# How the Pool engine carries its semaphore waits ahead of the indirect gathers and scatters of the expert passes

A Trainium2 kernel in raw Bass, reviewed for correctness before it was run.

## The reference

~~~python
import numpy as np
import jax
import jax.numpy as jnp
def _softmax(x, axis=-1):
    return jax.nn.softmax(x, axis=axis)
def _gelu(x):
    return jax.nn.gelu(x, approximate=True)
def _silu(x):
    return jax.nn.silu(x)
def _sigmoid(x):
    return jax.nn.sigmoid(x)
def _layernorm(x, axis=-1, eps=1e-05):
    m = jnp.mean(x, axis=axis, keepdims=True)
    v = jnp.var(x, axis=axis, keepdims=True)
    return (x - m) / jnp.sqrt(v + eps)
def _scatter_add(tgt, idx, src, axis=0):
    return tgt.at[idx].add(src)
def _segment_sum(src, seg, n):
    return jax.ops.segment_sum(src, seg, n)
kernel_name = 'mk_macaron_d1_jaxref_r8_9f1245'
def setup_inputs(seed: int=0):
    np.random.seed(seed)
    _w = jnp.asarray
    def _L0_attn_setup():
        import jax, jax.numpy as jnp
        import numpy as np
        NUM_HEADS = 8
        CHUNK = 64
        def _retention(q, k, v):
            B, Hn, L, DK = q.shape
            DV = v.shape[-1]
            C = CHUNK
            N = L // C
            dt = q.dtype
            gamma = (1.0 - jnp.exp2(-5.0 - jnp.arange(Hn, dtype=jnp.float32))).astype(dt)
            q = q * DK ** (-0.5)
            idx = jnp.arange(C)
            diff = idx[:, None] - idx[None, :]
            D = jnp.where(diff >= 0, gamma[:, None, None] ** diff, 0.0).astype(dt)
            decay_q = (gamma[:, None] ** (idx[None, :] + 1)).astype(dt)
            decay_k = (gamma[:, None] ** (C - 1 - idx[None, :])).astype(dt)
            decay_s = (gamma ** C).astype(dt)
            def to_chunks(x):
                return jnp.moveaxis(x.reshape(B, Hn, N, C, -1), 2, 0)
            qs, ks, vs = map(to_chunks, (q, k, v))
            def step(S, x):
                qc, kc, vc = x
                attn = jnp.einsum('bhid,bhjd->bhij', qc, kc) * D
                o_intra = jnp.einsum('bhij,bhje->bhie', attn, vc)
                o_inter = jnp.einsum('bhid,bhde->bhie', qc * decay_q[None, :, :, None], S)
                S_new = decay_s[None, :, None, None] * S + jnp.einsum('bhjd,bhje->bhde', kc * decay_k[None, :, :, None], vc)
                return (S_new, o_intra + o_inter)
            S0 = jnp.zeros((B, Hn, DK, DV), dt)
            _, o = jax.lax.scan(step, S0, (qs, ks, vs))
            return jnp.moveaxis(o, 0, 2).reshape(B, Hn, L, DV)
        def _xavier(key, fan_in, fan_out, gain=2 ** (-2.5)):
            limit = gain * np.sqrt(6.0 / (fan_in + fan_out))
            return jax.random.uniform(key, (fan_in, fan_out), jnp.float32, -limit, limit)
        key = jax.random.key(seed)
        k0, k1, k2, k3, k4 = jax.random.split(key, 5)
        B, L, D = (2, 512, 128)
        return {'hidden_states': jax.random.normal(k0, (B, L, D), jnp.float32), 'rel_pos': jnp.zeros((1,), jnp.float32), 'Wq': _xavier(k1, D, D), 'Wk': _xavier(k2, D, D), 'Wv': _xavier(k3, D, D), 'Wo': _xavier(k4, D, D)}
    _L0_attn_in = _L0_attn_setup()
    def _L0_ffn_setup():
        import jax, jax.numpy as jnp
        import numpy as np
        D_MODEL = 128
        D_FF = 512
        NUM_EXPERTS = 8
        TOP_K = 2
        BATCH = 4
        SEQ = 256
        key = jax.random.key(seed)
        ks = jax.random.split(key, 8)
        s = 0.02
        x = jax.random.normal(ks[0], (BATCH, SEQ, D_MODEL), dtype=jnp.float32)
        router_w = jax.random.normal(ks[1], (D_MODEL, NUM_EXPERTS), dtype=jnp.float32) * s
        router_b = jnp.zeros((NUM_EXPERTS,), dtype=jnp.float32)
        W1 = jax.random.normal(ks[2], (NUM_EXPERTS, D_MODEL, D_FF), dtype=jnp.float32) * s
        b1 = jnp.zeros((NUM_EXPERTS, D_FF), dtype=jnp.float32)
        W2 = jax.random.normal(ks[3], (NUM_EXPERTS, D_FF, D_MODEL), dtype=jnp.float32) * s
        b2 = jnp.zeros((NUM_EXPERTS, D_MODEL), dtype=jnp.float32)
        return {'x': x, 'router_w': router_w, 'router_b': router_b, 'W1': W1, 'b1': b1, 'W2': W2, 'b2': b2}
    _L0_ffn_in = _L0_ffn_setup()
    _d = {'L0_attn_hidden_states': _L0_attn_in['hidden_states'], 'L0_attn_rel_pos': _L0_attn_in['rel_pos'], 'L0_attn_Wq': _L0_attn_in['Wq'], 'L0_attn_Wk': _L0_attn_in['Wk'], 'L0_attn_Wv': _L0_attn_in['Wv'], 'L0_attn_Wo': _L0_attn_in['Wo'], 'L0_ffn_router_w': _L0_ffn_in['router_w'], 'L0_ffn_router_b': _L0_ffn_in['router_b'], 'L0_ffn_W1': _L0_ffn_in['W1'], 'L0_ffn_b1': _L0_ffn_in['b1'], 'L0_ffn_W2': _L0_ffn_in['W2'], 'L0_ffn_b2': _L0_ffn_in['b2']}
    _x0 = _d['L0_attn_hidden_states']
    _d['L0_attn_hidden_states'] = jax.random.normal(jax.random.fold_in(jax.random.key(seed), 1), (16, 256, 128), dtype=_x0.dtype)
    del _x0
    return _d
def reference(L0_attn_hidden_states, L0_attn_rel_pos, L0_attn_Wq, L0_attn_Wk, L0_attn_Wv, L0_attn_Wo, L0_ffn_router_w, L0_ffn_router_b, L0_ffn_W1, L0_ffn_b1, L0_ffn_W2, L0_ffn_b2):
    def _L0_attn_ref(hidden_states, rel_pos, Wq, Wk, Wv, Wo):
        import jax, jax.numpy as jnp
        import numpy as np
        NUM_HEADS = 8
        CHUNK = 64
        def _retention(q, k, v):
            B, Hn, L, DK = q.shape
            DV = v.shape[-1]
            C = CHUNK
            N = L // C
            dt = q.dtype
            gamma = (1.0 - jnp.exp2(-5.0 - jnp.arange(Hn, dtype=jnp.float32))).astype(dt)
            q = q * DK ** (-0.5)
            idx = jnp.arange(C)
            diff = idx[:, None] - idx[None, :]
            D = jnp.where(diff >= 0, gamma[:, None, None] ** diff, 0.0).astype(dt)
            decay_q = (gamma[:, None] ** (idx[None, :] + 1)).astype(dt)
            decay_k = (gamma[:, None] ** (C - 1 - idx[None, :])).astype(dt)
            decay_s = (gamma ** C).astype(dt)
            def to_chunks(x):
                return jnp.moveaxis(x.reshape(B, Hn, N, C, -1), 2, 0)
            qs, ks, vs = map(to_chunks, (q, k, v))
            def step(S, x):
                qc, kc, vc = x
                attn = jnp.einsum('bhid,bhjd->bhij', qc, kc) * D
                o_intra = jnp.einsum('bhij,bhje->bhie', attn, vc)
                o_inter = jnp.einsum('bhid,bhde->bhie', qc * decay_q[None, :, :, None], S)
                S_new = decay_s[None, :, None, None] * S + jnp.einsum('bhjd,bhje->bhde', kc * decay_k[None, :, :, None], vc)
                return (S_new, o_intra + o_inter)
            S0 = jnp.zeros((B, Hn, DK, DV), dt)
            _, o = jax.lax.scan(step, S0, (qs, ks, vs))
            return jnp.moveaxis(o, 0, 2).reshape(B, Hn, L, DV)
        def _xavier(key, fan_in, fan_out, gain=2 ** (-2.5)):
            limit = gain * np.sqrt(6.0 / (fan_in + fan_out))
            return jax.random.uniform(key, (fan_in, fan_out), jnp.float32, -limit, limit)
        B, L, Dm = hidden_states.shape
        Hd = Dm // NUM_HEADS
        q = (hidden_states @ Wq).reshape(B, L, NUM_HEADS, Hd).transpose(0, 2, 1, 3)
        k = (hidden_states @ Wk).reshape(B, L, NUM_HEADS, Hd).transpose(0, 2, 1, 3)
        v = (hidden_states @ Wv).reshape(B, L, NUM_HEADS, Hd).transpose(0, 2, 1, 3)
        o = _retention(q, k, v)
        o = o.transpose(0, 2, 1, 3).reshape(B, L, Dm)
        return o @ Wo
    def _L0_ffn_ref(x, router_w, router_b, W1, b1, W2, b2):
        import jax, jax.numpy as jnp
        import numpy as np
        D_MODEL = 128
        D_FF = 512
        NUM_EXPERTS = 8
        TOP_K = 2
        BATCH = 4
        SEQ = 256
        logits = jnp.einsum('bsd,de->bse', x, router_w) + router_b
        topk_scores, topk_idx = jax.lax.top_k(logits, TOP_K)
        topk_gates = jax.nn.softmax(topk_scores, axis=-1)
        onehot = jax.nn.one_hot(topk_idx, NUM_EXPERTS, dtype=x.dtype)
        combine = jnp.einsum('bsk,bske->bse', topk_gates, onehot)
        combine_e = jnp.moveaxis(combine, -1, 0)
        def expert_step(acc, params):
            w1, bb1, w2, bb2, c = params
            h = jax.nn.relu(jnp.einsum('bsd,df->bsf', x, w1) + bb1)
            y = jnp.einsum('bsf,fd->bsd', h, w2) + bb2
            return (acc + y * c[..., None], None)
        out, _ = jax.lax.scan(expert_step, jnp.zeros_like(x), (W1, b1, W2, b2, combine_e))
        return out
    x = L0_attn_hidden_states
    x = x + 0.5 * _L0_ffn_ref(_layernorm(x, axis=-1), L0_ffn_router_w, L0_ffn_router_b, L0_ffn_W1, L0_ffn_b1, L0_ffn_W2, L0_ffn_b2)
    x = x + _L0_attn_ref(_layernorm(x, axis=-1), L0_attn_rel_pos, L0_attn_Wq, L0_attn_Wk, L0_attn_Wv, L0_attn_Wo)
    x = x + 0.5 * _L0_ffn_ref(_layernorm(x, axis=-1), L0_ffn_router_w, L0_ffn_router_b, L0_ffn_W1, L0_ffn_b1, L0_ffn_W2, L0_ffn_b2)
    return x
_drawn_inputs = setup_inputs
def setup_inputs(seed=0):
    import zlib
    import numpy as np
    out = dict(_drawn_inputs(seed))
    spreads = {'L0_ffn_router_b': (0.0, 0.1), 'L0_ffn_b1': (0.0, 0.365), 'L0_ffn_b2': (0.0, 0.1)}
    factors = {'L0_attn_Wq': 4.192, 'L0_attn_Wk': 4.083, 'L0_attn_Wv': 4.175, 'L0_attn_Wo': 4.113}
    for name, (base, spread) in spreads.items():
        noise = np.random.default_rng([zlib.crc32(name.encode()), seed]).standard_normal(out[name].shape)
        drawn = base * np.exp(spread * noise) if base else spread * noise
        out[name] = jnp.asarray(drawn.astype(out[name].dtype))
    for name, factor in factors.items():
        out[name] = (out[name] * factor).astype(out[name].dtype)
    return out
~~~

## The kernel before

This version passed the check below.

Parts that the change does not touch are left out, as marked.

~~~python
from contextlib import ExitStack
import concourse.bass as bass
from concourse import mybir
FP32 = mybir.dt.float32
FP32R = mybir.dt.float32r
BF16 = mybir.dt.bfloat16
I32 = mybir.dt.int32
U32 = mybir.dt.uint32
ALU = mybir.AluOpType
ACT = mybir.ActivationFunctionType
AXX = mybir.AxisListType.X
SEQS, SEQ_LEN, D = 16, 256, 128
EXPERTS, FF = 8, 512
HEADS = 8
HEAD_DIM = D // HEADS
EPS = 1e-5
TILE = 128
ROWS = SEQS * SEQ_LEN
ROW_TILES = ROWS // TILE
PAIR = SEQ_LEN // TILE
PAIRS = ROW_TILES // PAIR
TOP_K = 2
PICKS = TOP_K * ROW_TILES
FF_CHUNKS = FF // TILE
SLOT_TILES = PICKS + EXPERTS - 1
EXPERT_STEP = FF + FF_CHUNKS
WEIGHT_LOADS = 2 * EXPERTS + 7
HOT = 8
FAR_BELOW = -3.0e38
AHEAD = 7
NOWHERE = float(1 << 20)
CONST_COLUMNS = {}
_at = 0
for _name, _width in (("identity", TILE), ("same_head", D), ("query_decay", TILE), ("key_decay", D),
                      ("before", TILE), ("column", TILE),
                      ("head_rows", HEADS), ("low_first", EXPERTS), ("pick_base", 1)):
    CONST_COLUMNS[_name] = (_at, _at + _width)
    _at += _width
CONST_WIDTH = _at
class Step:
    def __init__(self, c, turn=None, unroll=1):
        self.c, self.turn, self.unroll = c, turn, unroll
    @property
    def n(self):
        return self.c if self.turn is None else self.turn * self.unroll + self.c
    def after(self, k):
        return Step(self.c + k, self.turn, self.unroll)
    def within(self, count):
        return self.turn is not None or 0 <= self.c < count
    def slot(self, ring):
        return self.c % ring
    def round(self, ring):
        return self.c // ring if self.turn is None else self.turn * (self.unroll // ring) + self.c // ring
def wait_step(eng, sem, step, per=1):
    if step.turn is None and step.c < 0:
        return
    eng.wait_ge(sem, (step.n + 1) * per)
def wait_slot(eng, sems, step, per=16):
    if step.turn is None and step.c < 0:
        return
    ring = len(sems)
    eng.wait_ge(sems[step.slot(ring)], (step.round(ring) + 1) * per)
def run_steps(eng, count, unroll, lag, lead, body, group=None, tail=0):
    first = unroll + lag
    turns = max(0, (count - lead - tail - first) // unroll)
    for c in range(-lead, first):
        body(Step(c))
    if turns:
        with eng.Fori(0, turns) as turn:
            if group is not None:
                group(Step(first, turn, unroll))
            for c in range(first, first + unroll):
                body(Step(c, turn, unroll))
    for c in range(first + turns * unroll, count + lag):
        body(Step(c))
def build(nc, x_in, router_w, router_b, W1, b1, W2, b2, Wq, Wk, Wv, Wo, consts_in, score_decay_in, out):
    ctx = ExitStack()
    with ctx:
        def sb(name, shape, dt=FP32):
            return ctx.enter_context(nc.sbuf_tensor(name, shape, dt))
        def psum(name, width):
            return ctx.enter_context(nc.psum_tensor(name, [TILE, width], FP32))
        def sem(name):
            return ctx.enter_context(nc.semaphore(name))
        def sems(names, suffix):
            return {n: sem(f"{n}_{suffix}") for n in names.split()}
        def ring(name, count):
            return [sem(f"{name}_{i}") for i in range(count)]
        norm_rows = nc.dram_tensor("norm_rows", (ROWS, D), FP32, kind="Internal").ap()
        pick_rows = nc.dram_tensor("pick_rows", (TOP_K * ROWS, D), FP32, kind="Internal").ap()
        slot_rows = nc.dram_tensor("slot_rows", (SLOT_TILES * TILE, D), FP32, kind="Internal").ap()
        x = sb("x_rows", [TILE, ROW_TILES * D])
        consts = sb("consts", [TILE, CONST_WIDTH])
        const = {n: consts[:, a:b] for n, (a, b) in CONST_COLUMNS.items()}
        score_decay = sb("score_decay", [TILE, HEADS * TILE])
        w_q = sb("w_q", [D, D])
        w_kv = sb("w_kv", [D, 2 * D])
        w_o = sb("w_o", [D, D])
        w_router = sb("w_router", [D, TILE])
        bias_router = sb("bias_router", [TILE, EXPERTS])
        w1 = sb("w1", [D, EXPERTS * EXPERT_STEP])
        w2 = sb("w2", [TILE, EXPERTS * EXPERT_STEP])
        bias2 = sb("bias2", [TILE, EXPERTS * EXPERT_STEP])
        bias1_rows = sb("bias1_rows", [EXPERTS * FF_CHUNKS, TILE])
        before_bf = sb("before_bf", [TILE, TILE], BF16)
        ones_bf = sb("ones_bf", [TILE, TILE], BF16)
        ones_row = sb("ones_row", [TILE, EXPERTS * ROW_TILES])
        column_bf = sb("column_bf", [TILE, TILE], BF16)
        wait_carrier = sb("wait_carrier", [TILE, 1])
        stats = sb("stats", [TILE, 2, 2, PAIR, 6])
        moments = sb("moments", [TILE, 2, 2, PAIR, 2])
        var_eps = sb("var_eps", [TILE, 2, 2, PAIR])
        inv_var = sb("inv_var", [TILE, 2, 2, PAIR])
        inv_dev = sb("inv_dev", [TILE, 2, 2, PAIR])
        offset_dev = sb("offset_dev", [TILE, 2, 2, PAIR])
        norm = sb("norm", [TILE, 2, 2, PAIR * D])
        norm_first = sb("norm_first", [TILE, 4, PAIR * D])
        norm_t = sb("norm_t", [D, 2, 2, PAIR * TILE])
        logits = sb("logits", [TILE, ROW_TILES, EXPERTS])
        def per_expert(name, dt=FP32):
            return sb(name, [TILE, ROW_TILES, EXPERTS], dt)
        best = sb("best", [TILE, TOP_K, ROW_TILES])
        is_best = per_expert("is_best")
        ranked = per_expert("ranked")
        first_rank = sb("first_rank", [TILE, ROW_TILES])
        picks = sb("picks", [TILE, TOP_K, ROW_TILES, EXPERTS])
        pick = [picks[:, k, :, :] for k in range(TOP_K)]
        placed = sb("placed", [TILE, TOP_K, ROW_TILES, EXPERTS])
        other_logits = per_expert("other_logits")
        picked_bf = per_expert("picked_bf", BF16)
        counts = sb("counts", [TILE, EXPERTS, ROW_TILES])
        running = sb("running", [TILE, EXPERTS * ROW_TILES])
        total = sb("total", [TILE, EXPERTS + 1])
        padded_f = sb("padded_f", [TILE, EXPERTS])
        padded_i = sb("padded_i", [TILE, EXPERTS], I32)
        ends = sb("ends", [TILE, EXPERTS + 1])
        shift = sb("shift", [TILE, EXPERTS])
        place = per_expert("place")
        place_f = sb("place_f", [TILE, ROW_TILES, TOP_K])
        place_i = sb("place_i", [TILE, PICKS], I32)
        place_part_i = sb("place_part_i", [TILE, 2, PICKS], I32)
        place_low = sb("place_low", [TILE, PICKS])
        gap = sb("gap", [TILE, ROW_TILES])
        gap_exp = sb("gap_exp", [TILE, ROW_TILES])
        gap_sum = sb("gap_sum", [TILE, ROW_TILES])
        gate = sb("gate", [TILE, TOP_K, ROW_TILES])
        place_high_bf = sb("place_high_bf", [TILE, PICKS], BF16)
        V_STEP = TILE + HEAD_DIM
        v_or_hot = sb("v_or_hot", [TILE, 2 * PAIR * HEADS * V_STEP])
        hot_bf = v_or_hot[:, :].bitcast(BF16)
        low_hot = hot_bf[:, 0:2 * HOT * TILE].rearrange("p (u i n) -> p u i n", u=2, i=HOT)
        hot_bf = hot_bf[:, 2 * HOT * TILE:]
        high_hot = hot_bf[:, 0:2 * HOT * SLOT_TILES].rearrange("p (u i n) -> p u i n", u=2, i=HOT)
        hot_bf = hot_bf[:, 2 * HOT * SLOT_TILES:]
        high_value = hot_bf[:, 0:2 * HOT * 2 * SLOT_TILES].rearrange("p (u i v n) -> p u i v n", u=2, i=HOT, v=2)
        slot_row_f = sb("slot_row_f", [TILE, SLOT_TILES])
        slot_row_sum = sb("slot_row_sum", [TILE, SLOT_TILES])
        slot_row_i = sb("slot_row_i", [TILE, SLOT_TILES], I32)
        spare = sb("spare", [TILE, SLOT_TILES])
        slot_table = sb("slot_table", [TILE, SLOT_TILES + AHEAD, 2], U32)
        past_end = sb("past_end", [TILE, SLOT_TILES, EXPERTS - 1])
        tile_start = sb("tile_start", [TILE, SLOT_TILES])
        tile_expert_f = sb("tile_expert_f", [TILE, SLOT_TILES])
        expert_offset = sb("expert_offset", [TILE, SLOT_TILES], I32)
        row_index = sb("row_index", [TILE, 4 * 2], U32)
        got = sb("got", [TILE, 4, D])
        got_t = sb("got_t", [D, 2, TILE])
        w1_now = sb("w1_now", [D, 2, EXPERT_STEP])
        hidden_t = sb("hidden_t", [TILE, 2, FF])
        result = sb("result", [TILE, 4, D])
        back_index = sb("back_index", [TILE, 4 * PAIR * TOP_K], U32)
        back = sb("back", [TILE, 4, PAIR, TOP_K, D])
        def last_back(b, count):
            width = PAIR * TOP_K * D
            half = (w1, w2)[b // (PAIRS // 2)]
            b %= PAIRS // 2
            return half[:, b * width:(b + count) * width]
        q_high = sb("q_high", [D, 2, HEADS, SEQ_LEN], FP32R)
        q_low = sb("q_low", [D, 2, HEADS, SEQ_LEN], FP32R)
        q_t_high = sb("q_t_high", [D, SEQ_LEN], FP32R)
        q_t_low = sb("q_t_low", [D, 2, SEQ_LEN])
        k_high = sb("k_high", [D, 2, SEQ_LEN], FP32R)
        k_low = sb("k_low", [D, 2, SEQ_LEN], FP32R)
        q_later = sb("q_later", [D, 2, TILE])
        k_first = sb("k_first", [TILE, 2, D])
        v_blocks = v_or_hot[:, :].rearrange("p (u c s) -> p u c s", u=2, c=PAIR)
        state = sb("state", [D, 2, D])
        weights = sb("weights", [TILE, PAIR, HEADS * TILE])
        o_t = sb("o_t", [D, SEQ_LEN])
        def v_diagonal(u, c):
            return v_blocks[:, u, c, :].rearrange("p (h s) -> p h s", s=V_STEP)[:, :, 0:HEAD_DIM]
        bank01, bank23 = psum("bank01", 1024), psum("bank23", 1024)
        bank4, bank5, bank6, bank7 = (psum(f"bank{i}", 512) for i in range(4, 8))
        ps_scores = [bank01, bank23]
        ps_got_t = [bank01[:, 0:TILE], bank01[:, 512:512 + TILE]]
        ps_hidden_t = [bank4, bank5]
        ps_result = [bank6[:, 0:D], bank7[:, 0:D]]
        consts_loaded, router_loaded, weights_loaded = sem("consts_loaded"), sem("router_loaded"), sem("weights_loaded")
        x_loaded, x_rest_loaded = sem("x_loaded"), sem("x_rest_loaded")
        consts_ready, bias1_ps, bias1_ready = sem("consts_ready"), sem("bias1_ps"), sem("bias1_ready")
        router_zeroed, table_zeroed, v_zeroed = sem("router_zeroed"), sem("table_zeroed"), sem("v_zeroed")
        prep = [sems("stats_done moments_done var_ready inv_ready dev_ready offset_ready norm_ready norm_t_ps "
                     "norm_t_ready "
                     "logits_ps logits_ready", f"prep{f}") for f in range(2)]
        rows_stored = [ring(f"rows_stored_prep{f}", (4, 2)[f]) for f in range(2)]
        expert = [sems("index_copied got_t_ps got_t_ready w1_copied hidden_t_ps hidden_t_ready result_ps "
                       "result_ready", f"ffn{f}") for f in range(2)]
        route = [sems("chain picked ranks_ps gap_ready exp_ready high_ready column_ready base_ready low_ready "
                      "table_ps rows_ready experts_ready", f"route{f}") for f in range(2)]
        gathered = [ring(f"gathered_ffn{f}", 4) for f in range(2)]
        result_stored = [ring(f"result_stored_ffn{f}", 4) for f in range(2)]
        back_gathered, back_loaded = ring("back_gathered", 4), ring("back_loaded", PAIRS // 2)
        comb = [sems("index_copied first_added added", f"back{f}") for f in range(2)]
        att = sems("stats_done moments_done var_ready inv_ready dev_ready offset_ready norm_ready norm_t_ps "
                   "norm_t_ready qk_ps kv_ps q_t_high_ready q_t_low_ready k_high_ready k_ready q_high_ready q_low_ready kv_ready q_later_ready state_ps state_ready scores_ps0 scores_ps1 weights_ready0 "
                   "weights_ready1 o_ps o_ready proj_ps x_ready", "att")
        out_stored = sem("out_stored")
        SCORES_PS = [att["scores_ps0"], att["scores_ps1"]]
        WEIGHTS_READY = [att["weights_ready0"], att["weights_ready1"]]
        def norm_slot(s, which, b):
            return norm_first[:, b.slot(4), :] if s is prep[0] else norm[:, which, b.slot(2), :]
        def x_pair(step):
            return x[:, bass.ds(step.n * (PAIR * D), PAIR * D)]
        block = ctx.enter_context(nc.Block())
        @block.sync
        def _(sp):
            def rows_of(a, b):
                return x_in[a:b, :, :].rearrange("b (t p) d -> p (b t) d", p=TILE)
            sp.dma_start(x[:, 0:4 * PAIR * D].rearrange("p (t d) -> p t d", d=D), rows_of(0, 4)).then_inc(x_loaded, 16)
            sp.dma_start(x[:, 4 * PAIR * D:].rearrange("p (t d) -> p t d", d=D), rows_of(4, SEQS))\
              .then_inc(x_rest_loaded, 16)
            def store_norm(f, b, which):
                wait_step(sp, prep[f]["norm_ready"], b)
                sp.dma_start(norm_rows.rearrange("(p c) d -> p (c d)", p=TILE)[:, bass.ds(b.n * (PAIR * D), PAIR * D)],
                             norm_slot(prep[f], which, b)).then_inc(rows_stored[f][b.slot((4, 2)[f])], 16)
            def store_and_load(e):
                b = Step(e.c * 2, e.turn, e.unroll * 2)
                store_norm(0, b, 1)
                sp.dma_start(w1[:, bass.ds(e.n * EXPERT_STEP, FF)], W1[bass.ds(e.n, 1), :, :].rearrange("e p f -> p (e f)"))\
                  .then_inc(weights_loaded, 16)
                store_norm(0, b.after(1), 1)
                sp.dma_start(w2[:, bass.ds(e.n * EXPERT_STEP, FF)].rearrange("p (c d) -> p c d", d=D),
                             W2[bass.ds(e.n, 1), :, :].rearrange("e (c p) d -> p (e c) d", p=TILE))\
                  .then_inc(weights_loaded, 16)
            def store_result(f, j):
                wait_step(sp, expert[f]["result_ready"], j)
                sp.dma_start(slot_rows[bass.ds(j.n * TILE, TILE), :], result[:, j.slot(4), :])\
                  .then_inc(result_stored[f][j.slot(4)], 16)
            def load_back(i):
                width = 2 * PAIR * TOP_K * D
                sp.dma_start(last_back(2 * i, 2), pick_rows.rearrange("(p c) d -> p (c d)", p=TILE)
                             [:, i * width:(i + 1) * width]).then_inc(back_loaded[i], 16)
            def store_out(i):
                sp.wait_ge(comb[1]["added"], (2 * i + 2) * PAIR)
                sp.dma_start(out[2 * i:2 * i + 2, :, :].rearrange("b (t p) d -> p (b t) d", p=TILE),
                             x[:, 2 * i * PAIR * D:(2 * i + 2) * PAIR * D].rearrange("p (t d) -> p t d", d=D))\
                  .then_inc(out_stored, 16)
            run_steps(sp, EXPERTS, 2, 0, 0, store_and_load)
            sp.dma_start(bias1_rows[:, :], b1.rearrange("e (c p) -> (e c) p", p=TILE)).then_inc(weights_loaded, 16)
            sp.dma_start(bias2[:, :].rearrange("p (e f) -> p e f", e=EXPERTS)[:, :, 0:D],
                         b2.rearrange("e d -> (e d)").partition_broadcast(TILE)
                           .rearrange("p (e d) -> p e d", e=EXPERTS)).then_inc(weights_loaded, 16)
            for w, source in ((w_q[:, :], Wq), (w_kv[:, 0:D], Wk), (w_kv[:, D:2 * D], Wv), (w_o[:, :], Wo),
                              (score_decay[:, :], score_decay_in)):
                sp.dma_start(w, source).then_inc(weights_loaded, 16)
            run_steps(sp, SLOT_TILES, 4, 0, 0, lambda j: store_result(0, j))
            run_steps(sp, PAIRS, 2, 0, 0, lambda b: store_norm(1, b, 1))
            for s in range(4):
                sp.wait_ge(result_stored[1][s], len(range(s, SLOT_TILES, 4)) * 16)
            for i in range(PAIRS // 2):
                load_back(i)
            for i in range(PAIRS // 2):
                store_out(i)
            sp.wait_ge(out_stored, PAIRS // 2 * 16)
        @block.gpsimd
        def _(pool):
            nc.gpsimd.memset(slot_table[:, :, :].rearrange("p j c -> p (j c)"), 0).then_inc(table_zeroed, 1)
            def carry_wait(f):
                pool.wait_ge(route[f]["rows_ready"], 1)
            def gather_tile(f, j):
                n = j.slot(4) * 2
                nc.gpsimd.indirect_dma_start(
                    out=got[:, j.slot(4), :], out_offset=None, in_=norm_rows,
                    in_offset=bass.IndirectOffsetOnAxis(ap=row_index[:, n:n + 1], axis=0))\
                  .then_inc(gathered[f][j.slot(4)], 16)
            def gather_step(j):
                wait_step(pool, expert[0]["index_copied"], j)
                wait_step(pool, expert[0]["got_t_ps"], j.after(-4))
                carry_wait(0)
                gather_tile(0, j)
            def gather_scatter_step(j):
                done = j.after(-AHEAD)
                wait_step(pool, expert[1]["index_copied"], j)
                if j.within(SLOT_TILES):
                    wait_step(pool, expert[1]["got_t_ps"], j.after(-4))
                if done.within(SLOT_TILES):
                    wait_step(pool, expert[1]["result_ready"], done)
                carry_wait(1)
                if j.within(SLOT_TILES):
                    gather_tile(1, j)
                if done.within(SLOT_TILES):
                    n = j.slot(4) * 2 + 1
                    nc.gpsimd.indirect_dma_start(
                        out=pick_rows, out_offset=bass.IndirectOffsetOnAxis(ap=row_index[:, n:n + 1], axis=0),
                        in_=result[:, done.slot(4), :], in_offset=None, bounds_check=TOP_K * ROWS - 1,
                        oob_is_err=False).then_inc(result_stored[1][done.slot(4)], 16)
            def copy_back_index(b):
                u = b.slot(4)
                nc.gpsimd.tensor_copy(back_index[:, u * 4:u * 4 + 4],
                                      place_i[:, bass.ds(b.n * (PAIR * TOP_K), PAIR * TOP_K)].bitcast(U32))\
                  .then_inc(comb[0]["index_copied"], 1)
            def place_low_queries(b):
                u = b.slot(2)
                wait_step(pool, att["q_t_low_ready"], b)
                wait_step(pool, SCORES_PS[1], b.after(-2))
                for c in range(PAIR):
                    nc.gpsimd.tensor_tensor(q_low[:, u, :, c * TILE:(c + 1) * TILE],
                                            q_t_low[:, u, c * TILE:(c + 1) * TILE].unsqueeze(1)
                                            .to_broadcast([D, HEADS, TILE]),
                                            const["head_rows"].unsqueeze(2).to_broadcast([D, HEADS, TILE]), ALU.mult)\
                      .then_inc(att["q_low_ready"], 1)
            def gather_back(b):
                u = b.slot(4)
                wait_step(pool, comb[0]["index_copied"], b)
                wait_step(pool, comb[0]["added"], b.after(-4), PAIR)
                if b.after(1).within(PAIRS):
                    wait_slot(pool, back_gathered, b.after(1 - 4), 16 * 4)
                    copy_back_index(b.after(1))
                for t in range(PAIR):
                    for k in range(TOP_K):
                        n = u * 4 + t * TOP_K + k
                        nc.gpsimd.indirect_dma_start(
                            out=back[:, u, t, k, :], out_offset=None, in_=slot_rows,
                            in_offset=bass.IndirectOffsetOnAxis(ap=back_index[:, n:n + 1], axis=0))\
                          .then_inc(back_gathered[u], 16)
            def table_and_rows(f):
                pool.wait_ge(route[f]["rows_ready"], 1)
                for stored in rows_stored[f]:
                    pool.wait_ge(stored, PAIRS // len(rows_stored[f]) * 16)
            def column_numbers(f):
                def group(g):
                    u = g.slot(2)
                    wait_step(pool, route[f]["high_ready"], g)
                    wait_step(pool, route[f]["table_ps"], g.after(-2))
                    nc.gpsimd.tensor_tensor(high_value[:, u, :, 0, :], high_hot[:, u, :, :],
                                            column_bf[:, bass.ds(g.n * HOT, HOT)].unsqueeze(2)
                                            .to_broadcast([TILE, HOT, SLOT_TILES]), ALU.mult)\
                      .then_inc(route[f]["column_ready"], 1)
                run_steps(pool, PICKS // HOT, 2, 0, 0, group)
            column_numbers(0)
            table_and_rows(0)
            run_steps(pool, SLOT_TILES, 4, 0, 0, gather_step)
            nc.gpsimd.memset(v_or_hot[:, :], 0.0).then_inc(v_zeroed, 1)
            for s in range(4):
                pool.wait_ge(result_stored[0][s], len(range(s, SLOT_TILES, 4)) * 16)
            copy_back_index(Step(0))
            def middle(s):
                if s.after(1).within(PAIRS):
                    place_low_queries(s.after(1))
                if s.after(5).within(PAIRS):
                    gather_back(s.after(5))
            run_steps(pool, PAIRS, 4, 0, 5, middle, tail=1)
            column_numbers(1)
            table_and_rows(1)
            run_steps(pool, SLOT_TILES, 4, 8, 0, lambda j: gather_scatter_step(j)
                      if j.within(SLOT_TILES + AHEAD) else None)
        @block.scalar
        def _(act):
            act.dma_start(consts[:, :], consts_in).then_inc(consts_loaded, 16)
            act.dma_start(w_router[:, 0:EXPERTS], router_w).then_inc(router_loaded, 16)
            act.dma_start(bias_router[:, :], router_b.partition_broadcast(TILE)).then_inc(router_loaded, 16)
            def invert_deviation(s, b, which):
                u = b.slot(2)
                wait_step(act, s["inv_ready"], b)
                nc.scalar.activation(inv_dev[:, which, u, :], inv_var[:, which, u, :], ACT.Sqrt)\
                  .then_inc(s["dev_ready"], 1)
            def normalise(s, b, which, reader, stored=None):
                u = b.slot(2)
                wait_step(act, s["offset_ready"], b)
                last = b.after(-4 if s is prep[0] else -2)
                wait_step(act, reader, last)
                if stored is not None:
                    wait_slot(act, stored, last)
# ... lines 384 to 401 left out
            def exp_gap(f):
                act.wait_ge(route[f]["gap_ready"], 1)
                nc.scalar.activation(gap_exp[:, :], gap[:, :], ACT.Exp).then_inc(route[f]["exp_ready"], 1)
            def pick_bases(f):
                def group(g):
                    u = g.slot(2)
                    wait_step(act, route[f]["high_ready"], g)
                    wait_step(act, route[f]["table_ps"], g.after(-2))
                    nc.scalar.activation(high_value[:, u, :, 1, :], high_hot[:, u, :, :], ACT.Copy,
                                         scale=const["pick_base"]).then_inc(route[f]["base_ready"], 1)
                run_steps(act, PICKS // HOT, 2, 0, 0, group)
            def copy_got_t(f, j):
# ... lines 414 to 468 left out
        def _(dve):
            nc.vector.memset(w_router[:, EXPERTS:], 0.0).then_inc(router_zeroed, 1)
            nc.vector.memset(ones_bf[:, :], 1.0)
            nc.vector.memset(ones_row[:, :], 1.0)
            nc.vector.memset(total[:, 0:1], 0.0)
            nc.vector.memset(ends[:, 0:1], 0.0)
            dve.wait_ge(consts_loaded, 16)
            nc.vector.tensor_copy(before_bf[:, :], const["before"])
            nc.vector.tensor_copy(column_bf[:, :], const["column"])
            nc.vector.tensor_scalar(tile_start[:, :], const["column"][:, 0:SLOT_TILES], float(TILE), None, ALU.mult)\
              .then_inc(consts_ready, 1)
            def carry_wait():
                nc.vector.memset(wait_carrier[:, :], 0.0)
            def take_stats(s, b, which):
                u = b.slot(2)
                carry_wait()
                for t in range(PAIR):
                    last = nc.vector.bn_stats(stats[:, which, u, t, :], x[:, bass.ds((b.n * PAIR + t) * D, D)])
                last.then_inc(s["stats_done"], 1)
                wait_step(dve, s["stats_done"], b)
                carry_wait()
                for t in range(PAIR):
                    last = nc.vector.bn_aggr(moments[:, which, u, t, :], stats[:, which, u, t, :])
# ... lines 492 to 497 left out
            def scale_mean(s, b, which):
# ... lines 499 to 501 left out
                nc.vector.scalar_tensor_tensor(offset_dev[:, which, u, :], moments[:, which, u, :, 0], -1.0,
                                               inv_dev[:, which, u, :], ALU.mult, ALU.mult)\
                  .then_inc(s["offset_ready"], 1)
            def add_router_bias(s, b, ps):
# ... lines 506 to 521 left out
            def route_rows(f):
                r = route[f]
                done = [0]
                def link(ins):
# ... lines 526 to 532 left out
                for k in range(TOP_K):
                    link(nc.vector.tensor_reduce(best[:, k, :], scores[:, :, :], AXX, ALU.max))
                    link(nc.vector.tensor_tensor(is_best[:, :, :], scores[:, :, :], over_experts(best[:, k, :]),
                                                 ALU.is_equal))
                    link(nc.vector.tensor_tensor(ranked[:, :, :], is_best[:, :, :], rank, ALU.mult))
                    link(nc.vector.tensor_reduce(first_rank[:, :], ranked[:, :, :], AXX, ALU.max))
                    link(nc.vector.tensor_tensor(pick[k][:, :, :], over_experts(first_rank[:, :]), rank,
                                                 ALU.is_equal))
                    if k == 0:
                        link(nc.vector.scalar_tensor_tensor(other_logits[:, :, :], pick[0][:, :, :], FAR_BELOW,
                                                            logits[:, :, :], ALU.mult, ALU.add))
                        scores = other_logits
                nc.vector.tensor_tensor(picked_bf[:, :, :], pick[0][:, :, :], pick[1][:, :, :], ALU.add)\
# ... lines 546 to 549 left out
                link(nc.vector.tensor_copy(counts[:, :, :],
                                           bank4[:, 256:512].rearrange("p (t e) -> p e t", e=EXPERTS)))
                link(nc.vector.tensor_tensor_scan(running[:, :], ones_row[:, :],
                                                  counts[:, :, :].rearrange("p e t -> p (e t)"), 0.0,
                                                  ALU.mult, ALU.add))
                running_e = running[:, :].rearrange("p (e t) -> p e t", e=EXPERTS)
                nc.vector.tensor_copy(total[:, 1:EXPERTS + 1], running_e[:, :, ROW_TILES - 1])
# ... lines 557 to 560 left out
                link(nc.vector.tensor_copy(padded_f[:, :], padded_i[:, :]))
                link(nc.vector.tensor_tensor_scan(ends[:, 1:EXPERTS + 1], ones_row[:, 0:EXPERTS], padded_f[:, :],
                                                  0.0, ALU.mult, ALU.add))
                link(nc.vector.tensor_tensor(shift[:, :], ends[:, 0:EXPERTS], total[:, 0:EXPERTS], ALU.subtract))
                link(nc.vector.tensor_tensor(counts[:, :, :], counts[:, :, :],
# ... lines 566 to 570 left out
                link(nc.vector.tensor_tensor(placed[:, :, :, :].rearrange("p k t e -> p k (t e)"),
                                             picks[:, :, :, :].rearrange("p k t e -> p k (t e)"),
                                             place[:, :, :].rearrange("p t e -> p (t e)").unsqueeze(1)
                                             .to_broadcast([TILE, TOP_K, ROW_TILES * EXPERTS]), ALU.mult))
                link(nc.vector.tensor_reduce(place_f[:, :, :].rearrange("p t k -> p k t"), placed[:, :, :, :], AXX,
                                             ALU.add))
# ... lines 577 to 602 left out
                if f == 1:
                    link(nc.vector.tensor_scalar(spare[:, :], slot_row_sum[:, :], 0.0, NOWHERE, ALU.is_equal,
                                                 ALU.mult))
                    nc.vector.scalar_tensor_tensor(slot_table[:, AHEAD:, 1], slot_row_sum[:, :], -float(PICKS), spare[:, :],
                                                   ALU.add, ALU.add)
                nc.vector.tensor_scalar(slot_table[:, 0:SLOT_TILES, 0].bitcast(I32), slot_row_i[:, :],
                                        TOP_K.bit_length() - 1, None, ALU.logical_shift_right).then_inc(r["rows_ready"], 1)
                link(nc.vector.tensor_tensor(
                    past_end[:, :, :], tile_start[:, :].unsqueeze(2).to_broadcast([TILE, SLOT_TILES, EXPERTS - 1]),
                    ends[:, 1:EXPERTS].unsqueeze(1).to_broadcast([TILE, SLOT_TILES, EXPERTS - 1]), ALU.is_ge))
                link(nc.vector.tensor_reduce(tile_expert_f[:, :], past_end[:, :, :], AXX, ALU.add))
                nc.vector.tensor_scalar(expert_offset[:, :], tile_expert_f[:, :], float(EXPERT_STEP), None, ALU.mult)\
                  .then_inc(r["experts_ready"], 1)
                dve.wait_ge(r["exp_ready"], 1)
                link(nc.vector.tensor_scalar(gap_sum[:, :], gap_exp[:, :], 2.0, 2.0, ALU.mult, ALU.add))
                link(nc.vector.reciprocal(gate[:, 0, :], gap_sum[:, :]))
                link(nc.vector.tensor_tensor(gate[:, 1, :], gate[:, 0, :], gap_exp[:, :], ALU.mult))
            offsets = {}
            def load_offsets(first, count):
# ... lines 622 to 660 left out
            def add_pick(f, k, b):
# ... lines 662 to 667 left out
                for t in range(PAIR):
# ... lines 669 to 673 left out
                    nc.vector.scalar_tensor_tensor(row, got_back, gate[:, k, bass.ds(b.n * PAIR + t, 1)], row,
                                                   ALU.mult, ALU.add)\
                      .then_inc(comb[f]["added" if k else "first_added"], 1)
            def last_adds(s):
# ... lines 678 to 681 left out
            def weigh_scores(b, c):
                wait_step(dve, SCORES_PS[c], b)
                wait_step(dve, att["o_ps"], b.after(-1))
                nc.vector.tensor_tensor(weights[:, c, :], ps_scores[c][:, :], score_decay[:, :], ALU.mult)\
                  .then_inc(WEIGHTS_READY[c], 1)
            def copy_keys_values(b):
                u = b.slot(2)
                wait_step(dve, att["kv_ps"], b)
                wait_step(dve, att["o_ps"], b.after(-2))
                nc.vector.tensor_tensor(k_first[:, u, :], bank5[:, 0:D], const["key_decay"], ALU.mult)
                for c in range(PAIR):
                    last = nc.vector.tensor_copy(v_diagonal(u, c), bank5[:, D * (1 + c):D * (2 + c)]
                                                 .rearrange("p (h e) -> p h e", h=HEADS))
                last.then_inc(att["kv_ready"], 1)
            def split_queries_keys(b):
# ... lines 697 to 707 left out
                nc.vector.tensor_tensor(k_low[:, u, :], k_ps, k_high[:, u, :].bitcast(FP32), ALU.subtract)\
                  .then_inc(att["k_ready"], 1)
                nc.vector.tensor_tensor(q_later[:, u, :], bank4[:, TILE:SEQ_LEN], const["query_decay"], ALU.mult)\
                  .then_inc(att["q_later_ready"], 1)
            def mask_state(b):
                wait_step(dve, att["state_ps"], b)
                nc.vector.tensor_tensor(state[:, b.slot(2), :], bank5[:, 3 * D:4 * D], const["same_head"], ALU.mult)\
                  .then_inc(att["state_ready"], 1)
            def add_projection(b):
# ... lines 717 to 747 left out
            route_rows(0)
            dve.wait_ge(route[0]["experts_ready"], 1)
            dve.wait_ge(weights_loaded, 16 * WEIGHT_LOADS)
            dve.wait_ge(bias1_ps, 1)
# ... lines 752 to 759 left out
            route_rows(1)
            dve.wait_ge(route[1]["experts_ready"], 1)
            run_experts(1)
            for b in range(-1, PAIRS):
                last_adds(Step(b))
        @block.tensor
        def _(pe):
# ... lines 767 to 787 left out
            def route_rows(f):
                r = route[f]
                pe.wait_ge(r["picked"], 1)
                flat = picked_bf[:, :, :].rearrange("p t e -> p (t e)")
# ... lines 792 to 849 left out
            def run_experts(f):
                pe.wait_ge(route[f]["experts_ready"], 1)
                offsets.clear()
                run_steps(pe, SLOT_TILES, 4, 0, 3, lambda s: expert_step(f, s),
# ... lines 854 to 966 left out
def kernel(L0_attn_hidden_states, L0_attn_rel_pos, L0_attn_Wq, L0_attn_Wk, L0_attn_Wv, L0_attn_Wo,
# ... lines 968 to 980 left out
    ins = [nc.dram_tensor(n, a.shape, mybir.dt.from_np(a.dtype), kind="ExternalInput").ap()
           for n, a in arrays.items()]
    out = nc.dram_tensor("out_rows", (SEQS, SEQ_LEN, D), FP32, kind="ExternalOutput").ap()
# ... lines 984 to 986 left out
~~~

## The change

Each indirect DMA on the Pool queue follows several semaphore waits, and a cheap instruction placed in front takes those waits so that the DMA need not hold them. The change replaces a repeated wait on `rows_ready` with a one-element Pool multiply into a new scratch tensor, `pool_carrier`. This mirrors the carrier that the Vector engine already uses before its statistics instructions. Both expert passes use the same helper, which no longer needs the pass number.

~~~diff
--- before.py
+++ after.py
@@ -105,8 +105,9 @@
         before_bf = sb("before_bf", [TILE, TILE], BF16)
         ones_bf = sb("ones_bf", [TILE, TILE], BF16)
         ones_row = sb("ones_row", [TILE, EXPERTS * ROW_TILES])
         column_bf = sb("column_bf", [TILE, TILE], BF16)
+        pool_carrier = sb("pool_carrier", [1, 1])
         wait_carrier = sb("wait_carrier", [TILE, 1])
         stats = sb("stats", [TILE, 2, 2, PAIR, 6])
         moments = sb("moments", [TILE, 2, 2, PAIR, 2])
         var_eps = sb("var_eps", [TILE, 2, 2, PAIR])
@@ -274,10 +275,10 @@
             sp.wait_ge(out_stored, PAIRS // 2 * 16)
         @block.gpsimd
         def _(pool):
             nc.gpsimd.memset(slot_table[:, :, :].rearrange("p j c -> p (j c)"), 0).then_inc(table_zeroed, 1)
-            def carry_wait(f):
-                pool.wait_ge(route[f]["rows_ready"], 1)
+            def carry_wait():
+                nc.gpsimd.tensor_tensor(pool_carrier[:, :], ones_row[0:1, 0:1], ones_row[0:1, 0:1], ALU.mult)
             def gather_tile(f, j):
                 n = j.slot(4) * 2
                 nc.gpsimd.indirect_dma_start(
                     out=got[:, j.slot(4), :], out_offset=None, in_=norm_rows,
@@ -285,18 +286,18 @@
                   .then_inc(gathered[f][j.slot(4)], 16)
             def gather_step(j):
                 wait_step(pool, expert[0]["index_copied"], j)
                 wait_step(pool, expert[0]["got_t_ps"], j.after(-4))
-                carry_wait(0)
+                carry_wait()
                 gather_tile(0, j)
             def gather_scatter_step(j):
                 done = j.after(-AHEAD)
                 wait_step(pool, expert[1]["index_copied"], j)
                 if j.within(SLOT_TILES):
                     wait_step(pool, expert[1]["got_t_ps"], j.after(-4))
                 if done.within(SLOT_TILES):
                     wait_step(pool, expert[1]["result_ready"], done)
-                carry_wait(1)
+                carry_wait()
                 if j.within(SLOT_TILES):
                     gather_tile(1, j)
                 if done.within(SLOT_TILES):
                     n = j.slot(4) * 2 + 1
~~~

## The check

The check is the build for the chip, then a run in the instruction-level simulator with its race detector on. The run must end, and the outputs must be finite and agree with the reference within bounds. The ways it can end:

A. it passes
B. a data race: two accesses to the same memory (SBUF, PSUM or DRAM) that nothing orders, a PSUM bank conflict among them
C. a semaphore race: a wait that different increments can meet, or an increment or clear that is not ordered with a wait and can change what the wait sees
D. deadlock or hang: instructions wait on each other for ever, whether the build finds the cycle, the simulator stops, or the run times out
E. NaN or inf turns up in an output or on the way
F. wrong values: finite, but they differ from the reference by more than the check allows
G. a read of memory that was never written or still holds another tile's data, or an access out of bounds
H. the build refuses the kernel: no space, an operand or instruction that the hardware rules do not allow, or a check of the builder such as low-precision accumulation
I. the chip stops the program with an error

## The review, before the run

**Removed wait.** `carry_wait(f)` used to wait for `route[f]["rows_ready"]` to reach 1. `table_and_rows(f)` makes the same wait, plus the `rows_stored` waits, before each `run_steps(pool, SLOT_TILES, ...)`. No clear of that semaphore is shown, so every repeat was already satisfied. No ordering is lost, and `slot_table` and `norm_rows` stay covered.

**Waits that matter.** `index_copied`, `got_t_ps` at `j.after(-4)` and, in pass 1, `result_ready` at `done` all stand before the carrier. The carrier is a Pool engine instruction and the indirect DMA is generated by the Pool engine after it. If the last wait is attached to the multiply, the DMA is still queued behind it. The old code relied on the same program order: the scatter followed the gather with no wait of its own. `got` and `row_index` therefore keep their four-slot reuse guards. The scatter's read of `result` stays behind `result_ready`.

**Read of `ones_row`.** DVE fills all 128 partitions once with `nc.vector.memset(ones_row[:, :], 1.0)`, and no later write is shown. That memset has no increment, but it precedes `consts_ready` and, much later, the DVE instruction that raises `rows_ready`. Pool waits for `rows_ready` before its first carrier. The passing code uses the same pattern for `column_bf`: DVE writes it early and Pool reads it after only `high_ready`. Other readers of `ones_row`, such as the DVE scans, cause read against read only. The element is initialised and finite.

**Write of `pool_carrier`.** This place deserves the least trust. The 71 gather steps of pass 0 and the 78 steps of pass 1 (71 plus `AHEAD`) all write the same four bytes, and the instruction carries no increment. Waiting on `got_t_ps` of step j−4 says nothing formal about completion of the carriers of steps j−3 to j−1. Only Pool program order separates these writes.

The Trainium skill (GPSIMD Engine Reference) warns of a Pool instruction reading partitions that a different core wrote. Here nothing reads the scratch, and partition 0 always belongs to core 0, which takes its instructions in order. The writes cannot land in the wrong order in any way that matters. A detector that demands a semaphore between two writes of one engine would still object. The DVE `wait_carrier` is not full proof against that, since the `stats_done` wait separates the two carriers within one `take_stats`.

**Counts.** No increment is added or removed. Every producer still sees the same totals: `gathered`, `result_stored`, `index_copied`. The carrier waits on nothing new, so no new cycle can form.

**Space.** The listed SBUF tensors come to about 202,000 bytes per partition. The Trainium skill (SBUF — State Buffer) gives roughly 208 KiB usable, which is 212,992 bytes. A [1, 1] fp32 tensor adds 4 bytes, or a little more with padding, and fits. The shift of later tensors keeps fp32, int32 and bf16 operands aligned.

**Legality.** `tensor_tensor` with `ALU.mult` on fp32 inputs already appears on Pool in `place_low_queries`. All operands are in SBUF, start at partition 0 and are [1, 1]. Passing the same AP twice is only two reads. PSUM is not touched.

**Calls and loops.** Both call sites drop the argument, and the DVE helper of the same name lives in another function. The carrier uses no loop register, so it is the same in unrolled steps and in `Fori`.

**Numerics.** `pool_carrier` feeds nothing, so the outputs cannot change in value.

Chances: A 77%, B 14%, C 1%, D 2%, E 0.5%, F 1%, G 1.5%, H 2.5%, I 0.5%.

Forecast: A

## The result

The version failed with a data race.

~~~text
RaceCondition: Single-core race (core 0)
WRITE(pool_carrier) without proper synchronization with prior op WRITE(pool_carrier) which is Pool instruction #15, but this WRITE is only synchronized with Pool instructions through #14.
Prior Instruction I-323 :  PL TensorTensor wait:S[index_copied_ffn0]>=1 out=[dt.float32@pool_carrier_set:[[1, 1], [1, 1]]] in=[dt.float32@ones_row_set:[[256, 1], [1, 1]], dt.float32@ones_row_set:[[256, 1], [1, 1]]] op=AluOpType.mult 
Current Instruction I-328 :  PL TensorTensor wait:S[index_copied_ffn0]>=2 out=[dt.float32@pool_carrier_set:[[1, 1], [1, 1]]] in=[dt.float32@ones_row_set:[[256, 1], [1, 1]], dt.float32@ones_row_set:[[256, 1], [1, 1]]] op=AluOpType.mult 
~~~

## The repair

A later version passed the same check. Against the failing version:

~~~diff
--- before.py
+++ after.py
@@ -100,19 +100,19 @@
         bias_router = sb("bias_router", [TILE, EXPERTS])
         w1 = sb("w1", [D, EXPERTS * EXPERT_STEP])
         w2 = sb("w2", [TILE, EXPERTS * EXPERT_STEP])
         bias2 = sb("bias2", [TILE, EXPERTS * EXPERT_STEP])
         bias1_rows = sb("bias1_rows", [EXPERTS * FF_CHUNKS, TILE])
         before_bf = sb("before_bf", [TILE, TILE], BF16)
         ones_bf = sb("ones_bf", [TILE, TILE], BF16)
         ones_row = sb("ones_row", [TILE, EXPERTS * ROW_TILES])
         column_bf = sb("column_bf", [TILE, TILE], BF16)
-        pool_carrier = sb("pool_carrier", [1, 1])
+        pool_carrier = sb("pool_carrier", [1, 4])
         wait_carrier = sb("wait_carrier", [TILE, 1])
         stats = sb("stats", [TILE, 2, 2, PAIR, 6])
         moments = sb("moments", [TILE, 2, 2, PAIR, 2])
         var_eps = sb("var_eps", [TILE, 2, 2, PAIR])
         inv_var = sb("inv_var", [TILE, 2, 2, PAIR])
         inv_dev = sb("inv_dev", [TILE, 2, 2, PAIR])
         offset_dev = sb("offset_dev", [TILE, 2, 2, PAIR])
         norm = sb("norm", [TILE, 2, 2, PAIR * D])
         norm_first = sb("norm_first", [TILE, 4, PAIR * D])
@@ -198,19 +198,19 @@
         ps_result = [bank6[:, 0:D], bank7[:, 0:D]]
         consts_loaded, router_loaded, weights_loaded = sem("consts_loaded"), sem("router_loaded"), sem("weights_loaded")
         x_loaded, x_rest_loaded = sem("x_loaded"), sem("x_rest_loaded")
         consts_ready, bias1_ps, bias1_ready = sem("consts_ready"), sem("bias1_ps"), sem("bias1_ready")
         router_zeroed, table_zeroed, v_zeroed = sem("router_zeroed"), sem("table_zeroed"), sem("v_zeroed")
         prep = [sems("stats_done moments_done var_ready inv_ready dev_ready offset_ready norm_ready norm_t_ps "
                      "norm_t_ready "
                      "logits_ps logits_ready", f"prep{f}") for f in range(2)]
         rows_stored = [ring(f"rows_stored_prep{f}", (4, 2)[f]) for f in range(2)]
-        expert = [sems("index_copied got_t_ps got_t_ready w1_copied hidden_t_ps hidden_t_ready result_ps "
+        expert = [sems("index_copied carried got_t_ps got_t_ready w1_copied hidden_t_ps hidden_t_ready result_ps "
                        "result_ready", f"ffn{f}") for f in range(2)]
         route = [sems("chain picked ranks_ps gap_ready exp_ready high_ready column_ready base_ready low_ready "
                       "table_ps rows_ready experts_ready", f"route{f}") for f in range(2)]
         gathered = [ring(f"gathered_ffn{f}", 4) for f in range(2)]
         result_stored = [ring(f"result_stored_ffn{f}", 4) for f in range(2)]
         back_gathered, back_loaded = ring("back_gathered", 4), ring("back_loaded", PAIRS // 2)
         comb = [sems("index_copied first_added added", f"back{f}") for f in range(2)]
         att = sems("stats_done moments_done var_ready inv_ready dev_ready offset_ready norm_ready norm_t_ps "
                    "norm_t_ready qk_ps kv_ps q_t_high_ready q_t_low_ready k_high_ready k_ready q_high_ready q_low_ready kv_ready q_later_ready state_ps state_ready scores_ps0 scores_ps1 weights_ready0 "
@@ -270,39 +270,41 @@
                 sp.wait_ge(result_stored[1][s], len(range(s, SLOT_TILES, 4)) * 16)
             for i in range(PAIRS // 2):
                 load_back(i)
             for i in range(PAIRS // 2):
                 store_out(i)
             sp.wait_ge(out_stored, PAIRS // 2 * 16)
         @block.gpsimd
         def _(pool):
             nc.gpsimd.memset(slot_table[:, :, :].rearrange("p j c -> p (j c)"), 0).then_inc(table_zeroed, 1)
-            def carry_wait():
-                nc.gpsimd.tensor_tensor(pool_carrier[:, :], ones_row[0:1, 0:1], ones_row[0:1, 0:1], ALU.mult)
+            def carry_wait(f, j):
+                wait_step(pool, expert[f]["carried"], j.after(-4))
+                nc.gpsimd.tensor_tensor(pool_carrier[:, j.slot(4):j.slot(4) + 1], ones_row[0:1, 0:1],
+                                        ones_row[0:1, 0:1], ALU.mult).then_inc(expert[f]["carried"], 1)
             def gather_tile(f, j):
                 n = j.slot(4) * 2
                 nc.gpsimd.indirect_dma_start(
                     out=got[:, j.slot(4), :], out_offset=None, in_=norm_rows,
                     in_offset=bass.IndirectOffsetOnAxis(ap=row_index[:, n:n + 1], axis=0))\
                   .then_inc(gathered[f][j.slot(4)], 16)
             def gather_step(j):
                 wait_step(pool, expert[0]["index_copied"], j)
                 wait_step(pool, expert[0]["got_t_ps"], j.after(-4))
-                carry_wait()
+                carry_wait(0, j)
                 gather_tile(0, j)
             def gather_scatter_step(j):
                 done = j.after(-AHEAD)
                 wait_step(pool, expert[1]["index_copied"], j)
                 if j.within(SLOT_TILES):
                     wait_step(pool, expert[1]["got_t_ps"], j.after(-4))
                 if done.within(SLOT_TILES):
                     wait_step(pool, expert[1]["result_ready"], done)
-                carry_wait()
+                carry_wait(1, j)
                 if j.within(SLOT_TILES):
                     gather_tile(1, j)
                 if done.within(SLOT_TILES):
                     n = j.slot(4) * 2 + 1
                     nc.gpsimd.indirect_dma_start(
                         out=pick_rows, out_offset=bass.IndirectOffsetOnAxis(ap=row_index[:, n:n + 1], axis=0),
                         in_=result[:, done.slot(4), :], in_offset=None, bounds_check=TOP_K * ROWS - 1,
                         oob_is_err=False).then_inc(result_stored[1][done.slot(4)], 16)
             def copy_back_index(b):
~~~

## Which parts matter

Each of these was run through the same check:

- only the part of the repair at lines 109 to 109 (from `pool_carrier = sb("pool_carrier", [1, 1])`) of the failing version: was refused by the build ("AssertionError: tensor_tensor free size mismatch: AP[0] has 4 elements per partition, AP[1] has 1 elements per partition /   line 353, in _: run_steps(pool, SLOT_TILES, 4, 0, 0, gather_step) /   line 67, in run_steps: body(Step(c))")
- only the part of the repair at lines 207 to 207 (from `expert = [sems("index_copied got_t_ps got_t_ready w1_copied hidden_t_p`) of the failing version: failed with a data race, as before
- the repair without its part at lines 109 to 109 (from `pool_carrier = sb("pool_carrier", [1, 1])`) of the failing version: was refused by the build ("IndexError: slice (Some(1), Some(2), None) for dimension 1 is out of range [0, 1] for [1, 1] /   line 355, in _: run_steps(pool, SLOT_TILES, 4, 0, 0, gather_step) /   line 67, in run_steps: body(Step(c))")

## Why

**The fault.** The new helper is an engine instruction with a destination:

`nc.gpsimd.tensor_tensor(pool_carrier[:, :], ones_row[0:1, 0:1], ones_row[0:1, 0:1], ALU.mult)`

`pool_carrier` is one element, so every step of both expert passes writes the same four bytes. The multiply has no `.then_inc`, so a carrier raises no semaphore of its own on completion for a later step to wait on. The helper it replaced, `pool.wait_ge(route[f]["rows_ready"], 1)`, wrote nothing and could not conflict with itself.

**The order of events.** `run_steps(pool, SLOT_TILES, 4, 0, 0, gather_step)` has lag 0 and lead 0, so steps 0 to 3 are written out before the loop. `wait_step` asks for `(step.n + 1) * per`, so step 0 waits for `index_copied` to reach 1 and step 1 for it to reach 2. Those are the waits printed on the two instructions of the message, so the pair is the carriers of steps 0 and 1.

In these steps `wait_step(pool, expert[0]["got_t_ps"], j.after(-4))` emits nothing, because `wait_step` returns when `step.c < 0`. The only new wait in step 1 is on `index_copied`. The code of the index copy is left out, but the previous carrier signals nothing that it could wait for.

The detector says so: the first write is Pool instruction #15, and the second is "only synchronized with Pool instructions through #14". Program order on Pool did not count as order between the two writes. A data race is reported at the second carrier.

**The repair.** It gives the carriers four elements and a semaphore `carried` for each pass. Step j writes element `j.slot(4)`, increments `carried`, and first waits for `carried` of step j−4. Step 4, for example, reuses element 0 and waits for `carried` to reach 1. Steps 0 to 3 write four different elements and need no wait.

Every reuse inside a pass is thereby ordered by a semaphore. This is real ordering of the conflicting writes, not a way around the detector, though no value depended on it.

**What the partial runs decide.**
- The `carried` name alone still races, since nothing increments it or waits on it.
- The [1, 4] tensor alone is refused, because the unchanged helper writes all of `pool_carrier[:, :]` from a one-element input.
- Everything except the [1, 4] tensor is refused, because slot 1 lies outside [1, 1].

The tensor, the semaphore and the new helper body belong together. The changed call sites only pass `f` and `j`. The indirect DMAs are untouched.

**Not settled.** Four elements without the semaphore may only move the race to step 4, where element 0 is written again, unless the detector accepts the chain through the gather of step 0 and its `got_t_ps` as order; not run. One element with a wait on `carried` of step j−1 should also order the writes, at the price of waiting for the preceding carrier each step; not run. Returning to the old wait-only helper restores the version that passed.

What orders the last carriers of pass 0 before the first of pass 1 is not spelled out by a `carried` wait. The repaired version passed, so some other chain of semaphores satisfied the detector there.

## On a chip

Probably only the checker objects: nothing reads `pool_carrier`, and every carrier writes the same product of the same `ones_row` element. The Trainium skill (GPSIMD Engine Reference) says consecutive Pool instructions are no barrier between Q7 cores, but it gives partition 0 always to core 0, so even the cores cannot disagree here. This rests on that page and the code; no run on a chip is shown.

## The review in hindsight

The review found the place. It named the write of `pool_carrier` as least trustworthy, saw that "the instruction carries no increment" and that "Only Pool program order separates these writes." It even wrote that "A detector that demands a semaphore between two writes of one engine would still object." It then forecast a pass, with 14% on the race.

The step that went wrong is "The writes cannot land in the wrong order in any way that matters." That answers whether the chip would give wrong values. The check also runs a race detector, which asks whether the two writes are ordered, whoever reads them. The forecast rested on in-order issue on one engine satisfying it, which nothing shown had established.

The code already pointed the other way. `take_stats` puts `wait_step(dve, s["stats_done"], b)` between a DVE instruction and the next that depends on it, on the same engine. The review noticed that this wait separates the two DVE carriers, and so that the precedent did not vouch for the Pool one, but gave that little weight. Its findings on the removed wait, the read of `ones_row`, space and legality were not contradicted by the run.

## What to carry to other kernels

A dummy instruction with a destination, added to carry a wait, is itself a write, and it needs ordering like any other. When a scratch destination is rewritten every trip, look for an increment on the earlier write or, as with `stats_done` in `take_stats`, on an engine instruction after it, and a wait on it before the later write, or for an explicit drain between the two; program order on one engine did not satisfy the race detector here. That no one reads the bytes, or that the values are equal, does not answer a detector of unordered writes. For a ring of slots, check both the extra space and that some semaphore wait or an explicit drain orders the old write before the trip that reuses its slot.
